# A change to a kernel

A Trainium2 kernel in raw Bass. Each change is traced through the code before it is run; then its result is given, and at the end why.

## The inputs

From the reference program:

~~~python
kernel_name = 'mk_hybrid_d2_jaxref_r8_1fa5bc'
~~~

The reference program's inputs, by name, type and shape:

~~~text
L0_attn_a_x: float32 [32, 256, 128]
L0_attn_a_ln_gamma: float32 [128]
L0_attn_a_ln_beta: float32 [128]
L0_attn_a_in_w_f: float32 [512, 128]
L0_attn_a_conv_w_f: float32 [256, 1, 4]
L0_attn_a_conv_b_f: float32 [256]
L0_attn_a_xp_w_f: float32 [40, 256]
L0_attn_a_dtp_w_f: float32 [256, 8]
L0_attn_a_dtp_b_f: float32 [256]
L0_attn_a_A_log_f: float32 [256, 16]
L0_attn_a_D_f: float32 [256]
L0_attn_a_out_w_f: float32 [128, 256]
L0_attn_a_in_w_b: float32 [512, 128]
L0_attn_a_conv_w_b: float32 [256, 1, 4]
L0_attn_a_conv_b_b: float32 [256]
L0_attn_a_xp_w_b: float32 [40, 256]
L0_attn_a_dtp_w_b: float32 [256, 8]
L0_attn_a_dtp_b_b: float32 [256]
L0_attn_a_A_log_b: float32 [256, 16]
L0_attn_a_D_b: float32 [256]
L0_attn_a_out_w_b: float32 [128, 256]
L0_attn_a_proj_w: float32 [128, 256]
L0_attn_a_proj_b: float32 [128]
L0_attn_b_A: float32 [128, 128]
L0_attn_b_B: float32 [128, 128]
L0_attn_b_C: float32 [128, 128]
L0_attn_b_gamma: float32 [128]
L0_attn_b_beta: float32 [128]
L0_ffn_dw_kernel: float32 [128, 1, 3]
L0_ffn_dw_bias: float32 [128]
L0_ffn_pw_w: float32 [128, 128]
L0_ffn_pw_b: float32 [128]
L0_ffn_router_w: float32 [8, 128]
L0_ffn_router_b: float32 [8]
L0_ffn_expert_w: float32 [8, 128, 128]
L0_ffn_expert_b: float32 [8, 128]
L0_ffn_out_w: float32 [128, 128]
L0_ffn_out_b: float32 [128]
L0_ffn_norm_w: float32 [128]
L0_ffn_ff_down_w: float32 [32, 128]
L0_ffn_ff_down_b: float32 [32]
L0_ffn_ff_up_w: float32 [128, 32]
L0_ffn_ff_up_b: float32 [128]
L1_attn_a_qkv_w: float32 [128, 384]
L1_attn_a_qkv_b: float32 [384]
L1_attn_a_rq_w: float32 [128, 32]
L1_attn_a_rq_b: float32 [32]
L1_attn_a_rkv_w: float32 [128, 64]
L1_attn_a_rkv_b: float32 [64]
L1_attn_a_rout_w: float32 [32, 128]
L1_attn_a_rout_b: float32 [128]
L1_attn_a_out_w: float32 [128, 128]
L1_attn_a_out_b: float32 [128]
L1_attn_a_gl_w: float32 [8, 1]
L1_attn_a_gr_w: float32 [8, 1]
L1_attn_b_Wq: float32 [128, 128]
L1_attn_b_Wk: float32 [128, 128]
L1_attn_b_Wv: float32 [128, 128]
L1_attn_b_Wo: float32 [128, 128]
L1_ffn_ln_gamma: float32 [128]
L1_ffn_ln_beta: float32 [128]
L1_ffn_router_w: float32 [128, 8]
L1_ffn_gate_up_w: float32 [8, 128, 1024]
L1_ffn_down_w: float32 [8, 512, 128]
L1_ffn_shared_gate_up_w: float32 [128, 256]
L1_ffn_shared_down_w: float32 [128, 128]
~~~

## The kernel

This version passes the check below. Parts that the changes do not touch are left out, as marked.

~~~python
from contextlib import ExitStack, contextmanager
import numpy as np
import concourse.bass as bass
from concourse import mybir
F32 = mybir.dt.float32
F32R = mybir.dt.float32r
BF16 = mybir.dt.bfloat16
ALU = mybir.AluOpType
ACT = mybir.ActivationFunctionType
AX_X = mybir.AxisListType.X
D = 128
NSEQ, S = 32, 256
TOK = NSEQ * S
T = 512
SEQ_T = T // S
NT = TOK // T
LEAD = 64
NST = 16
RANK = 8
NE = 8
# ... lines 21 to 39 left out
def layer_norm(nc, stage, mem, src, dst, affine=None, twice=False, residual=None, route=None):
    with ExitStack() as ctx:
# ... lines 42 to 44 left out
        ps_mean = [mem.bank[0], mem.bank[1]]
        ps_var = [mem.bank[2], mem.bank[3]]
        rstd1 = [mem.bank[4], mem.bank[5]]
        rstd = [mem.bank[6], mem.bank[7]]
        (mean_ready, centered, squared, var_ready, log_done, rstd_ready, added, scaled, shifted, logits_ready, logits_read) = ctx.enter_context(
            signals(nc, stage, "mean", "centered", "squared", "var", "log", "rstd", "added", "scaled", "shifted", "logits", "logits_read"))
# ... lines 51 to 61 left out
        def _(pe):
# ... lines 63 to 69 left out
            def logits(t):
# ... lines 71 to 189 left out
def mamba(nc, mem, X, U):
    w = mem.w
    UNITS = 2 * NT
    CHUNK, SLOTS = 2, 4
# ... lines 194 to 199 left out
    with ExitStack() as ctx:
        def sb(name, shape, dt=F32):
            return ctx.enter_context(nc.sbuf_tensor("mamba_" + name, [D, *shape], dt))
# ... lines 203 to 210 left out
        first = sb("first", [T], BF16)
        second = sb("second", [T], BF16)
        parts = sb("parts", [2, T], BF16)
# ... lines 214 to 248 left out
        def _(sp):
# ... lines 250 to 253 left out
            for q in range(UNITS):
# ... lines 255 to 260 left out
                for c in range(CHUNKS):
                    chunk = q * CHUNKS + c
                    sp.wait_ge(bu_ready, CHUNK * (chunk - SLOTS + 1) + LEAD)
                    rows = b_rows[q % 2, c * CHUNK:(c + 1) * CHUNK, :].rearrange("n t -> (n t)")
# ... lines 265 to 269 left out
        def _(pool):
# ... lines 271 to 300 left out
            def drive(q, n):
                J = NST * q + n
# ... lines 303 to 314 left out
            def weigh(J):
                pool.wait_ge(scanned, 2 * J + 2 + LEAD)
                pool.sem_inc(PASSED[0], 1)
                q, n = J // NST, J % NST
                pool.wait_ge(c_landed[q % 2], 16 * (q // 2 + 1) + LEAD)
                pool.sem_inc(PASSED[0], 1)
                c = c_rows[:, q % 2, POOLED_C.index(n), :].unsqueeze(1).to_broadcast([D, 2, T])
                nc.gpsimd.tensor_tensor(bu[:, J % BU, :, :], bu[:, J % BU, :, :], c, ALU.mult).then_inc(weighed_pool, 1)
# ... lines 323 to 325 left out
            for q in range(UNITS):
                more = q + 1 < UNITS
                for n in range(NST):
                    J = NST * q + n
# ... lines 330 to 342 left out
        def _(pe):
# ... lines 344 to 346 left out
            def convolve(q, h, half):
# ... lines 348 to 352 left out
                to = by_seq(work[position["conv", q, h] % 2])
# ... lines 354 to 358 left out
            def project_gate(q, h):
                d = q % 2
                to = by_seq(claim(("gate", q, h)))
                nc.tensor.matmul(to, w["in_" + DIRS[d]][:, 256 + h * 128:256 + (h + 1) * 128], xpad[:, d, :, PAD:PAD + S],
                                 start=True, stop=True).then_inc(work_ready, 1)
            def project_u(q):
                d = q % 2
                to = claim(("xdbl", q, 0))
# ... lines 367 to 371 left out
            def project_dt(q, h):
                to = claim(("dt", q, h))
# ... lines 374 to 400 left out
            def out(q):
                to = claim(("out", q, 0))
# ... lines 403 to 547 left out
        def _(dve):
# ... lines 549 to 557 left out
            def weigh(J):
                dve.wait_ge(c_ready, vector_until[J + 1] + LEAD)
                dve.wait_ge(scanned, 2 * J + 2 + LEAD)
                nc.vector.tensor_tensor(bu[:, J % BU, :, :], bu[:, J % BU, :, :], c_bc.unsqueeze(1).to_broadcast([D, 2, T]), ALU.mult).then_inc(weighed_vector, 1)
# ... lines 562 to 566 left out
            for q in range(UNITS):
                for n in range(NST):
                    J = NST * q + n
# ... lines 570 to 576 left out
SUB = T // 128
NB = TOK // 128
def over_experts(one):
    return one.unsqueeze(2).to_broadcast([128, NB, NE])
class Choice:
    def __init__(self, nc, ctx, stage, mem, logits):
        def sb(name, *shape):
            return ctx.enter_context(nc.sbuf_tensor(stage + "_" + name, [128, *shape], F32))
        self.nc, self.logits = nc, logits
        self.rev = mem.const["rev"].unsqueeze(1).to_broadcast([128, NB, NE])
        self.hits, self.rest = sb("hits", NB, NE), sb("rest", NB, NE)
        self.first, self.second = sb("first", NB, NE), sb("second", NB, NE)
        self.max1, self.max2, self.at1, self.at2 = sb("max1", NB), sb("max2", NB), sb("at1", NB), sb("at2", NB)
        self.power, self.total, self.w1, self.w2 = sb("power", NB), sb("total", NB), sb("w1", NB), sb("w2", NB)
        (self.step, self.gap_ready, self.power_ready) = ctx.enter_context(signals(nc, stage, "step", "gap", "power"))
    def pick(self, dve, n, of, top, at, hit):
        nc, step = self.nc, self.step
        nc.vector.tensor_reduce(top[:, :], of, AX_X, ALU.max).then_inc(step, 1)
        dve.wait_ge(step, n + 1 + LEAD)
        nc.vector.tensor_tensor(self.hits[:, :, :], of, over_experts(top[:, :]), ALU.is_equal).then_inc(step, 1)
        dve.wait_ge(step, n + 2 + LEAD)
        nc.vector.tensor_tensor(self.hits[:, :, :], self.hits[:, :, :], self.rev, ALU.mult).then_inc(step, 1)
        dve.wait_ge(step, n + 3 + LEAD)
        nc.vector.tensor_reduce(at[:, :], self.hits[:, :, :], AX_X, ALU.max).then_inc(step, 1)
        dve.wait_ge(step, n + 4 + LEAD)
        nc.vector.tensor_tensor(hit[:, :, :], self.rev, over_experts(at[:, :]), ALU.is_equal).then_inc(step, 1)
        dve.wait_ge(step, n + 5 + LEAD)
    def vector(self, dve):
        nc, step = self.nc, self.step
# ... lines 606 to 623 left out
        (weighed, done) = ctx.enter_context(signals(nc, stage + "_comb", "weighed", "done"))
# ... lines 625 to 655 left out
        def sb(name, *shape):
            return ctx.enter_context(nc.sbuf_tensor(stage + "_" + name, [D, *shape], F32))
# ... lines 658 to 660 left out
        (zeroed, padded, conv_ready, c_ready, x1_ready, stored, logits_ready, logits_read) = ctx.enter_context(signals(
            nc, stage, "zeroed", "padded", "conv", "c", "x1", "stored", "logits", "logits_read"))
# ... lines 663 to 734 left out
def split_comb(nc, dve, comb, rest, parts, split):
# ... lines 736 to 739 left out
    nc.vector.tensor_copy(parts[:, :, NE:2 * NE], rest).then_inc(split, 1)
    dve.wait_ge(split, 3 + LEAD)
    nc.vector.tensor_tensor(parts[:, :, 2 * NE:3 * NE], rest, parts[:, :, NE:2 * NE], ALU.subtract).then_inc(split, 1)
# ... lines 743 to 748 left out
def l0_experts(nc, stage, mem, U, comb):
    w = mem.w
    PAIRS = NE // 2
    with ExitStack() as ctx:
        def sb(name, *shape, dt=F32):
# ... lines 754 to 768 stand in the diff
        @block.gpsimd
        def _(pool):
# ... lines 771 to 777 stand in the diff
                nc.gpsimd.tensor_tensor(x[:, s, 1, :], U[:, cols(t)], x[:, s, 0, :], ALU.subtract).then_inc(x_ready, 1)
            def tile(t, s, last):
                for p in range(PAIRS):
                    pool.wait_ge(weighed_ready, NE * t + 2 * p + 2 + LEAD)
                    pool.sem_inc(PASSED[0], 1)
                    nc.gpsimd.tensor_tensor(weighed[:, 2 * p, :], weighed[:, 2 * p, :], weighed[:, 2 * p + 1, :], ALU.add).then_inc(paired, 1)
                    if p == 0 and not last:
# ... lines 785 to 790 stand in the diff
            tiles_with_next(pool, tile)
        @block.tensor
        def _(pe):
            def turn(t, s):
                pe.wait_ge(parts_copied, t + 1 + LEAD)
# ... lines 796 to 802 stand in the diff
                    pe.wait_ge(x_ready, t + 1 + LEAD)
                pe.wait_ge(ye_ready, NE * t + e - 1 + LEAD)
                high, low = mem.expert_high[:, e * D:(e + 1) * D], mem.expert_low[:, e * D:(e + 1) * D]
                nc.tensor.matmul(mem.bank[e % 2], high, x[:, s, 0, :], start=True, stop=False)
                nc.tensor.matmul(mem.bank[e % 2], high, x[:, s, 1, :], start=False, stop=False)
                nc.tensor.matmul(mem.bank[e % 2], low, x[:, s, 0, :], start=False, stop=True).then_inc(expert_ready, 1)
            def spread(t, s, e):
# ... lines 810 to 816 stand in the diff
                pe.wait_ge(out_read, t - 1 + LEAD)
                nc.tensor.matmul(mem.bank[4 + s], w["out"], total[:, s, :], start=True, stop=True).then_inc(out_ready, 1)
            def tile(t, s, last):
                for e in range(NE):
                    expert(t, s, e)
                    spread(t, s, e)
# ... lines 823 to 829 left out
        @block.scalar
        def _(act):
# ... lines 832 to 838 stand in the diff
                nc.scalar.activation(x[:, s, 0, :], U[:, cols(t)], ACT.Identity).then_inc(x_high, 1)
            def tile(t, s, last):
                for e in range(NE):
                    act.wait_ge(expert_ready, NE * t + e + 1 + LEAD)
                    act.wait_ge(weighed_ready, NE * t + e - 1 + LEAD)
                    nc.scalar.activation(ye[:, e % 2, :], mem.bank[e % 2], ACT.Silu, bias=w["expert_b"][:, e:e + 1]).then_inc(ye_ready, 1)
# ... lines 845 to 852 left out
        def _(dve):
            def weigh(t, e):
                dve.wait_ge(ye_ready, NE * t + e + 1 + LEAD)
                dve.wait_ge(spread_ready, NE * t + e + 1 + LEAD)
                nc.vector.tensor_tensor(weighed[:, e, :], ye[:, e % 2, :], mem.bank[2 + e % 2], ALU.mult).then_inc(weighed_ready, 1)
# ... lines 858 to 885 left out
def rms_norm(nc, stage, mem, U, weight):
    with ExitStack() as ctx:
        def sb(name, *shape):
            return ctx.enter_context(nc.sbuf_tensor(stage + "_" + name, [D, *shape], F32))
        sq, logv = sb("sq", 2, T), sb("logv", 2, T)
        rstd = [mem.bank[2], mem.bank[3]]
# ... lines 892 to 965 left out
def l0_ffn(nc, stage, mem, X, U):
    with ExitStack() as ctx:
        logits = ctx.enter_context(nc.sbuf_tensor(stage + "_logits", [128, NB, NE], F32))
# ... lines 969 to 976 left out
def rnn(nc, mem, U, H, split):
    w = mem.w
    with ExitStack() as ctx:
# ... lines 980 to 994 left out
        def _(pe):
# ... lines 996 to 998 left out
            def chunk(c, par, more):
                for k in range(STEPS):
# ... lines 1001 to 1003 left out
                    first = isinstance(c, int) and c == 0 and k == 0
# ... lines 1005 to 1040 left out
def project_add(nc, stage, mem, weight, src, dst, bias=None):
# ... lines 1042 to 1068 left out
def recurrent(nc, mem, X, U, split):
    layer_norm(nc, "rnn_ln", mem, X, U)
    with nc.sbuf_tensor("H", [D, TOK], F32) as H:
# ... lines 1072 to 1079 left out
NBLK = 2 * TOK // BLK + NE - 1
ROW = D + 4
QUART = BLK // 128
GU = 2 * F
# ... lines 1084 to 1106 left out
class SplitExperts:
    SLOTS = 3
    def __init__(self, nc, ctx, mem, dram, where):
        self.nc, self.mem, self.dram, self.where = nc, mem, dram, where
        mem.moe, mem.moe_where = dram, where
        mem.shared = ctx.enter_context(nc.sbuf_tensor("shared_parts", [D, 2, 2, 128], F32R))
        mem.shared_down = ctx.enter_context(nc.sbuf_tensor("shared_down", [D, D], F32))
    def allocate(self, ctx):
        nc = self.nc
        self.whole = ctx.enter_context(nc.sbuf_tensor("split_whole", [D, self.SLOTS, GU], F32))
        self.parts = ctx.enter_context(nc.sbuf_tensor("split_parts", [D, self.SLOTS, 2, GU], F32R))
# ... lines 1118 to 1158 left out
            nc.gpsimd.tensor_tensor(self.parts_of(i, 1), self.whole[:, i % SLOTS, 0:self.columns(i)[1]], self.parts_of(i, 0), ALU.subtract).then_inc(self.done, 1)
class Routing:
    pass
# ... lines 1162 to 1168 stand in the diff
    w = mem.w
    PICKED, PLACED = 11, 20
    with ExitStack() as ctx:
        def sb(name, *shape):
            return ctx.enter_context(nc.sbuf_tensor(stage + "_" + name, [128, *shape], F32))
        sq, logv = sb("sq", 2, T), sb("logv", 2, T)
        hits, rest = sb("hits", GB, NE), sb("rest", GB, NE)
        first, second = sb("first", GB, NE), sb("second", GB, NE)
        max1, max2, at2 = sb("max1", GB), sb("max2", GB), sb("at2", GB)
        power, total = sb("power", GB), sb("total", GB)
        chosen, restart, place, running = sb("chosen", NE, GB), sb("restart", NE, GB), sb("place", NE, GB), sb("running", NE, GB)
        slots, seen, base = sb("slots", 2, GB), sb("seen", NE), sb("base", NE)
        past = sb("past", NE, CHUNKS_OF)
        counts, needed, ends, starts, ones = sb("counts", NE), sb("needed", NE), sb("ends", NE), sb("starts", NE), sb("ones", NE)
        open_, begun = sb("open", NBLK, NE), sb("begun", NBLK, NE)
        expert, begin, held, chunk = sb("of_block", NBLK), sb("begin", NBLK), sb("held", NBLK), sb("chunk", NBLK)
        ps_mean, ps_var, rstd, small = [mem.bank[0], mem.bank[1]], [mem.bank[2], mem.bank[3]], mem.bank[4], mem.bank[5]
        (mean_ready, centered, squared, var_ready, log_done, rstd_ready, scaled, shifted, logits_ready, step, gap_ready, power_ready, counted, prefixed,
         small_read, made, slots_ready, meta_ready, rows_turned, rows_taken, summed, planned) = ctx.enter_context(signals(
             nc, stage, "mean", "centered", "squared", "var", "log", "rstd", "scaled", "shifted", "logits", "step", "gap", "power", "counted", "prefixed",
             "small_read", "made", "slots", "meta", "rows_turned", "rows_taken", "summed", "planned"))
        block = ctx.enter_context(nc.Block())
        by_token = lambda ap: ap.rearrange("p e j -> p j e")
# ... lines 1192 to 1197 stand in the diff
            return (t - 4) // GT if t >= 4 and t % GT == 0 and (t - 4) // GT < NG else None
        @block.gpsimd
        def _(pool):
            nc.gpsimd.memset(restart[:, :, :], 1.0).then_inc(made, 1)
            nc.gpsimd.memset(ones[:, :], 1.0).then_inc(made, 1)
            nc.gpsimd.memset(seen[:, :], 0.0).then_inc(made, 1)
# ... lines 1204 to 1206 left out
            nc.gpsimd.tensor_copy(plan.sent[:, :, D + 3], w["rows"]).then_inc(made, 1)
            pool.wait_ge(made, 5 + LEAD)
            pool.sem_inc(PASSED[0], 1)
            for t in range(FRONT):
                pool.wait_ge(rows_taken, t + 1 + LEAD)
                pool.sem_inc(PASSED[0], 1)
                pool.wait_ge(slots_ready, t // GT + 1 + LEAD)
                pool.sem_inc(PASSED[0], 1)
                pool.wait_ge(meta_ready, t // GT + 1 + LEAD)
                pool.sem_inc(PASSED[0], 1)
                plan.scatter(t)
        @block.tensor
        def _(pe):
            def mean(t):
                pe.wait_ge(centered, t - 1 + LEAD)
                nc.tensor.matmul(ps_mean[t % 2], mem.avg, src[:, cols(t)], start=True, stop=True).then_inc(mean_ready, 1)
            def var(t):
                pe.wait_ge(squared, t + 1 + LEAD)
                pe.wait_ge(log_done, t - 1 + LEAD)
                nc.tensor.matmul(ps_var[t % 2], mem.avg, sq[:, t % 2, :], start=True, stop=True).then_inc(var_ready, 1)
            def turn_rows(t):
                pe.wait_ge(shifted, t + 1 + LEAD)
                pe.wait_ge(rows_taken, t - 1 + LEAD)
                for j in range(SUB):
                    at = t * T + j * 128
                    last = nc.tensor.transpose(mem.bank[6 + t % 2][:, j * 128:(j + 1) * 128], dst[:, at:at + 128], mem.ident)
# ... lines 1233 to 1260 stand in the diff
            pe.wait_ge(small_read, NG + LEAD)
            nc.tensor.matmul(small[:, 0:NE], w["all"], seen[:, :], start=True, stop=True).then_inc(summed, 1)
        @block.scalar
        def _(act):
            def square(t):
                act.wait_ge(centered, t + 1 + LEAD)
                act.wait_ge(var_ready, t - 1 + LEAD)
                nc.scalar.activation(sq[:, t % 2, :], dst[:, cols(t)], ACT.Square).then_inc(squared, 1)
            def rsqrt(t):
                act.wait_ge(var_ready, t + 1 + LEAD)
                nc.scalar.activation(logv[:, t % 2, :], ps_var[t % 2], ACT.Ln, bias=mem.eps2, scale=1.0 + EPS).then_inc(log_done, 1)
                act.wait_ge(log_done, t + 1 + LEAD)
                act.wait_ge(scaled, t + LEAD)
                nc.scalar.activation(rstd, logv[:, t % 2, :], ACT.Exp, scale=-0.5).then_inc(rstd_ready, 1)
            def take_rows(t):
                act.wait_ge(rows_turned, t + 1 + LEAD)
                nc.scalar.activation(plan.sent[:, t * SUB:(t + 1) * SUB, 0:D], mem.bank[6 + t % 2].rearrange("p (s d) -> p s d", s=SUB),
                                     ACT.Identity).then_inc(rows_taken, 1)
            def raise_gap(g):
                act.wait_ge(gap_ready, g + 1 + LEAD)
                nc.scalar.activation(power[:, :], power[:, :], ACT.Exp).then_inc(power_ready, 1)
            nc.scalar.preload_act_table_set(LN_AND_EXP)
            square(0)
            for t in range(NT + 3):
                if t + 1 < NT:
# ... lines 1286 to 1295 stand in the diff
                dve.wait_ge(mean_ready, t + 1 + LEAD)
                nc.vector.tensor_tensor(dst[:, cols(t)], src[:, cols(t)], ps_mean[t % 2], ALU.subtract).then_inc(centered, 1)
            def scale(t):
                dve.wait_ge(rstd_ready, t + 1 + LEAD)
                dve.wait_ge(squared, t + 1 + LEAD)
                nc.vector.scalar_tensor_tensor(dst[:, cols(t)], dst[:, cols(t)], affine[0], rstd, ALU.mult, ALU.mult).then_inc(scaled, 1)
                dve.wait_ge(scaled, t + 1 + LEAD)
                nc.vector.tensor_scalar(dst[:, cols(t)], dst[:, cols(t)], affine[1], None, ALU.add).then_inc(shifted, 1)
            def pick(n, of, top, at, hit):
                nc.vector.tensor_reduce(top, of, AX_X, ALU.max).then_inc(step, 1)
                dve.wait_ge(step, n + 1 + LEAD)
                nc.vector.tensor_tensor(hits[:, :, :], of, over_e(top), ALU.is_equal).then_inc(step, 1)
                dve.wait_ge(step, n + 2 + LEAD)
                nc.vector.tensor_tensor(hits[:, :, :], hits[:, :, :], rev, ALU.mult).then_inc(step, 1)
                dve.wait_ge(step, n + 3 + LEAD)
                nc.vector.tensor_reduce(at, hits[:, :, :], AX_X, ALU.max).then_inc(step, 1)
# ... lines 1312 to 1323 stand in the diff
                nc.vector.tensor_tensor(power[:, :], max2[:, :], max1[:, :], ALU.subtract).then_inc(gap_ready, 1)
                nc.vector.tensor_tensor(by_token(chosen[:, :, :]), first[:, :, :], second[:, :, :], ALU.add).then_inc(step, 1)
                dve.wait_ge(made, 5 + LEAD)
                dve.wait_ge(step, n + 12 + LEAD)
# ... lines 1328 to 1335 stand in the diff
                nc.vector.tensor_tensor(place[:, :, :], place[:, :, :], base[:, :].unsqueeze(2).to_broadcast([128, NE, GB]), ALU.add).then_inc(step, 1)
                dve.wait_ge(step, n + 16 + LEAD)
                nc.vector.tensor_tensor(first[:, :, :], first[:, :, :], by_token(place[:, :, :]), ALU.mult).then_inc(step, 1)
                nc.vector.tensor_tensor(second[:, :, :], second[:, :, :], by_token(place[:, :, :]), ALU.mult).then_inc(step, 1)
                dve.wait_ge(step, n + 17 + LEAD)
                nc.vector.tensor_reduce(slots[:, 0, :], first[:, :, :], AX_X, ALU.add).then_inc(step, 1)
                dve.wait_ge(step, n + 18 + LEAD)
                nc.vector.tensor_reduce(slots[:, 1, :], second[:, :, :], AX_X, ALU.add).then_inc(step, 1)
                dve.wait_ge(step, n + PLACED + LEAD)
                nc.vector.tensor_copy(plan.slots[:, :, subs], slots[:, :, :]).then_inc(slots_ready, 1)
            def weight(g):
                subs = slice(g * GB, (g + 1) * GB)
                dve.wait_ge(power_ready, g + 1 + LEAD)
                nc.vector.tensor_scalar(total[:, :], power[:, :], 1.0, None, ALU.add).then_inc(planned, 1)
                dve.wait_ge(planned, 2 * g + 1 + LEAD)
                nc.vector.reciprocal(plan.sent[:, subs, D], total[:, :]).then_inc(planned, 1)
                dve.wait_ge(planned, 2 * g + 2 + LEAD)
                nc.vector.tensor_tensor(plan.sent[:, subs, D + 1], power[:, :], plan.sent[:, subs, D], ALU.mult).then_inc(meta_ready, 1)
            def plan_blocks():
                n = 2 * NG
                over_blocks = lambda of_e: of_e.unsqueeze(1).to_broadcast([128, NBLK, NE])
                ordinals = w["blocks"].unsqueeze(2).to_broadcast([128, NBLK, NE])
                dve.wait_ge(summed, 1 + LEAD)
                nc.vector.tensor_copy(counts[:, :], small[:, 0:NE]).then_inc(planned, 1)
                dve.wait_ge(planned, n + 1 + LEAD)
                starts_of = w["starts"].unsqueeze(1).to_broadcast([128, NE, CHUNKS_OF])
                nc.vector.tensor_tensor(past[:, :, :], counts[:, :].unsqueeze(2).to_broadcast([128, NE, CHUNKS_OF]), starts_of, ALU.is_gt).then_inc(planned, 1)
                dve.wait_ge(planned, n + 2 + LEAD)
                nc.vector.tensor_reduce(needed[:, :], past[:, :, :], AX_X, ALU.add).then_inc(planned, 1)
                dve.wait_ge(planned, n + 3 + LEAD)
                nc.vector.tensor_tensor_scan(ends[:, :], ones[:, :], needed[:, :], 0.0, ALU.mult, ALU.add).then_inc(planned, 1)
                dve.wait_ge(planned, n + 4 + LEAD)
                nc.vector.tensor_tensor(starts[:, :], ends[:, :], needed[:, :], ALU.subtract).then_inc(planned, 1)
                nc.vector.tensor_tensor(open_[:, :, :], over_blocks(ends[:, :]), ordinals, ALU.is_le).then_inc(planned, 1)
                dve.wait_ge(planned, n + 6 + LEAD)
                nc.vector.tensor_tensor(begun[:, :, :], over_blocks(starts[:, :]), ordinals, ALU.is_le).then_inc(planned, 1)
                nc.vector.tensor_reduce(expert[:, :], open_[:, :, :], AX_X, ALU.add).then_inc(planned, 1)
                dve.wait_ge(planned, n + 8 + LEAD)
                nc.vector.tensor_tensor(begun[:, :, :], begun[:, :, :], open_[:, :, :], ALU.subtract).then_inc(planned, 1)
                nc.vector.tensor_scalar(expert[:, :], expert[:, :], float(NE - 1), None, ALU.min).then_inc(planned, 1)
                dve.wait_ge(planned, n + 10 + LEAD)
                nc.vector.tensor_tensor(open_[:, :, :], begun[:, :, :], over_blocks(starts[:, :]), ALU.mult).then_inc(planned, 1)
                nc.vector.tensor_tensor(begun[:, :, :], begun[:, :, :], over_blocks(counts[:, :]), ALU.mult).then_inc(planned, 1)
                dve.wait_ge(planned, n + 12 + LEAD)
                nc.vector.tensor_reduce(begin[:, :], open_[:, :, :], AX_X, ALU.add).then_inc(planned, 1)
                nc.vector.tensor_reduce(held[:, :], begun[:, :, :], AX_X, ALU.add).then_inc(planned, 1)
                dve.wait_ge(planned, n + 14 + LEAD)
                nc.vector.tensor_tensor(chunk[:, :], w["blocks"], begin[:, :], ALU.subtract).then_inc(planned, 1)
                dve.wait_ge(planned, n + 15 + LEAD)
                nc.vector.scalar_tensor_tensor(plan.limit[:, :], chunk[:, :], -float(BLK), held[:, :], ALU.mult, ALU.add)
                nc.vector.tensor_scalar(chunk[:, :], chunk[:, :], float(CHUNKS_OF - 1), None, ALU.min).then_inc(planned, 1)
                dve.wait_ge(planned, n + 16 + LEAD)
                nc.vector.scalar_tensor_tensor(plan.block[:, :], expert[:, :], float(CHUNKS_OF), chunk[:, :], ALU.mult, ALU.add)
                nc.vector.tensor_copy(plan.expert[:, :], expert[:, :])
                nc.vector.tensor_scalar(plan.mark[:, :], expert[:, :], -1.0, float(NE), ALU.mult, ALU.add)
# ... lines 1391 to 1404 stand in the diff
    G = len(chunks)
    results, parts_dram = mem.scratch["results"], mem.scratch["gate_up"]
    blocks_of_pairs = mem.scratch["pairs"].rearrange("(n r) c -> n r c", r=BLK)
    with ExitStack() as ctx:
        def sb(name, *shape, dt=F32):
            return ctx.enter_context(nc.sbuf_tensor(stage + "_" + name, [D, *shape], dt))
# ... lines 1411 to 1690 left out
def l1_ffn(nc, stage, mem, X, U, out=None):
    with ExitStack() as ctx:
        plan = Routing()
        plan.sent = ctx.enter_context(nc.sbuf_tensor(stage + "_sent", [128, NB, ROW], F32))
        plan.slots = ctx.enter_context(nc.sbuf_tensor(stage + "_slots", [128, 2, NB], mybir.dt.uint32))
        plan.mark = ctx.enter_context(nc.sbuf_tensor(stage + "_mark", [128, NBLK], F32))
        plan.limit = ctx.enter_context(nc.sbuf_tensor(stage + "_limit", [128, NBLK], F32))
        plan.expert = ctx.enter_context(nc.sbuf_tensor(stage + "_expert", [128, NBLK], mybir.dt.int32))
        plan.block = ctx.enter_context(nc.sbuf_tensor(stage + "_block", [128, NBLK], mybir.dt.int32))
        plan.scattered = ctx.enter_context(from_zero(nc, stage + "_scattered", *"0123"))
# ... lines 1701 to 1705 left out
        plan.scatter = scatter
        l1_front(nc, stage + "_front", mem, X, U, (mem.w["l1_gamma"], mem.w["l1_beta"]), plan)
        l1_experts(nc, stage + "_moe", mem, X, U, plan, out)
HEADS, HD = 16, 8
LHEADS, LD = 4, 32
LAT = 64
POOLED = S // LAT
QB = 2
SCALE = float(HD) ** -0.5
class GateMix:
    def __init__(self, mem):
        self.mem = mem
    def allocate(self, nc, ctx, stage):
        def sb(name, *shape):
            return ctx.enter_context(nc.sbuf_tensor(stage + "_" + name, [128, *shape], F32))
        self.nc = nc
        self.lat = sb("lat_tile", 2, T)
        self.both = sb("both", QB, 2, D)
# ... lines 1724 to 1733 left out
        tile, at = s // 4, s % 4 * 128
# ... lines 1735 to 1744 left out
        nc, both = self.nc, self.both[:, s % QB, :, :]
# ... lines 1746 to 1763 left out
    def finish(self, dve, s, heads_ready):
        nc, z, both = self.nc, self.z[:, s % QB, :], self.both[:, s % QB, :, :]
# ... lines 1766 to 1768 left out
        nc.vector.tensor_tensor(by_head, by_head, z.unsqueeze(2).to_broadcast([128, HEADS, HD]), ALU.mult).then_inc(self.scaled, 1)
        dve.wait_ge(self.scaled, s + 1 + LEAD)
        nc.vector.tensor_tensor(both[:, 0, :], both[:, 0, :], both[:, 1, :], ALU.add).then_inc(heads_ready, 1)
G, GH = 4, 4
# ... lines 1773 to 1775 left out
STEPS_A = NSEQ * QB
T_LAG, O_LAG = 2, 3
def stacked_attention(nc, stage, mem, U, rope, masks, seeds, valid=None, mix=None):
    w = mem.w
    dram = mem.scratch["qk"]
# ... lines 1781 to 1787 stand in the diff
        whole = sb("whole", 2, T) if rope else None
        v = sb("v", VR, SUB, HEADS * (HD + 1) + WIDE - HD - 1)
        q_st = sb("q_st", 2, G, T, dt=F32R)
# ... lines 1791 to 1795 left out
        powers = sb("powers", PT, GH * 128)
        sums = sb("sums", 2, G * 128)
        inverse = sb("inverse", 2, G, GH)
        (work_ready, work_read, hi_ready, lo_ready, turned_ready, whole_ready, v_stored, cleared, bd_cleared, st_cleared, kst_cleared, rows_stored, s_ready, s_read, q_max_ready, q_bd_ready,
         t_ready, seeded, powers_ready, weighed, sums_ready, tok_ready, inverted, masked, heads_ready) = ctx.enter_context(signals(
# ... lines 1801 to 1809 left out
        S_BANK, T_BANK, O_BANK = (0, 1), (2, 3), (4, 6)
# ... lines 1811 to 1870 left out
        def _(sp):
# ... lines 1872 to 1875 left out
            def spread(name, to, tile, landed):
                for i in range(GH):
                    for part in range(PARTS):
                        rows = dram[tile % 2, source(name, part), 32 * i:32 * i + 32, :].rearrange("(g j) t -> j g t", g=G)
# ... lines 1880 to 1889 left out
            def spread_diagonal(b):
                if b >= 2:
                    sp.wait_ge(s_read, s_number(2 * (b - 2) + 1, 7) + 1 + LEAD)
                for i in range(GH):
                    for part in range(PARTS):
                        rows = dram[b // 2 % 2, source("k", part), 32 * i:32 * i + 32, b % 2 * S:b % 2 * S + S].rearrange("(g j) t -> j g t", g=G)
# ... lines 1896 to 1971 left out
        def _(pe):
# ... lines 1973 to 1997 left out
            def scores(s, k):
# ... lines 1999 to 2007 left out
                to = mem.bank[S_BANK[number % 2]].rearrange("p (h k) -> p h k", h=n)
# ... lines 2009 to 2018 left out
            def scores_turned(s, k):
# ... lines 2020 to 2026 left out
                to = mem.bank[T_BANK[number % 2]].rearrange("p (h q) -> p h q", h=GH)
# ... lines 2028 to 2038 left out
            def weigh(s, k):
                b, qb = place(s)
                tile, in_b, _ = in_tile(s)
                g, c = t_units(s)[k]
                number = t_number(s, k)
                if k == 0:
                    pe.wait_ge(sums_ready, s - 1 + LEAD)
                    pe.wait_ge(v_stored, tile + 1 + LEAD)
                pe.wait_ge(powers_ready, number + 1 + LEAD)
                for i in range(GH):
                    at = (GH * i + g) * (HD + 1)
                    last = nc.tensor.matmul(mem.psum[32 * i:32 * i + WIDE, O_BANK[s % 2], g * 128:(g + 1) * 128],
                                            v[:, tile % VR, in_b * QB + c, at:at + WIDE], powers[:, number % PT, i * 128:(i + 1) * 128],
                                            start=(c == 0), stop=(c == qb), skip_group_check=True)
                last.then_inc(weighed, 1)
            def turn_sums(s):
# ... lines 2055 to 2057 left out
                for g in range(G):
                    last = nc.tensor.transpose(tok[:, g * 128:(g + 1) * 128], sums[:, s % 2, g * 128:(g + 1) * 128], mem.ident)
# ... lines 2060 to 2062 left out
            pending = []
            for s in range(LAST):
                for part, ks in enumerate(quarters(s)):
                    for k in ks:
                        if k < len(s_units(s)):
                            scores(s, k)
                        if k < len(t_units(s - T_LAG)):
                            scores_turned(s - T_LAG, k)
# ... lines 2071 to 2078 stand in the diff
                        use_work(use)
        @block.scalar
        def _(act):
            def high(name, tile):
                a = "qk".index(name)
                act.wait_ge(rows_stored, 16 * tile + LEAD)
                if rope:
                    act.wait_ge(whole_ready, 2 * tile + a + 1 + LEAD)
                    act.sem_inc(PASSED[0], 1)
                    nc.scalar.activation(qk[:, a, 0, :], whole[:, a, :], ACT.Identity).then_inc(hi_ready, 1)
                else:
                    act.wait_ge(work_ready, taken((name, tile)) + LEAD)
                    nc.scalar.activation(qk[:, a, 0, :], bank_of((name, tile)), ACT.Identity, bias=w["qk_b"][:, a:a + 1]).then_inc(hi_ready, 1)
# ... lines 2092 to 2114 left out
            for i in range(GH):
                for part in range(PARTS):
                    rows = dram[0, source("k", part), 32 * i:32 * i + 32, 0:S].rearrange("(g j) t -> j g t", g=G)
# ... lines 2118 to 2141 left out
        def _(dve):
# ... lines 2143 to 2155 left out
            def take_v(tile):
# ... lines 2157 to 2159 left out
                to = v[:, tile % VR, :, 0:HEADS * (HD + 1)].rearrange("p a (h e) -> p a h e", h=HEADS)[:, :, :, 0:HD]
# ... lines 2161 to 2251 left out
def latent_attention(nc, mem, U):
    w = mem.w
    NLAT = NSEQ * LAT
    with ExitStack() as ctx:
        def sb(name, *shape, dt=F32):
            return ctx.enter_context(nc.sbuf_tensor("lat_" + name, [128, *shape], dt))
# ... lines 2258 to 2269 left out
        rows = sb("out_rows", 2, T)
# ... lines 2271 to 2276 left out
        T_BANK = (3, 4)
# ... lines 2278 to 2316 left out
        def _(pe):
# ... lines 2318 to 2331 left out
            def scores(u):
# ... lines 2333 to 2338 left out
                to = s_bank.rearrange("p (a h k) -> p a h k", a=QB, h=LHEADS)
# ... lines 2340 to 2351 left out
            def scores_turned(u):
                pe.wait_ge(q_bd_ready, u + 1 + LEAD)
                for qb in range(QB):
                    pe.wait_ge(powers_ready, 2 * u + qb - 1 + LEAD)
                    to = mem.psum[0:LAT, T_BANK[qb], :].rearrange("p (h q) -> p h q", h=LHEADS)
# ... lines 2357 to 2359 left out
            def weigh(u):
                pe.wait_ge(sums_ready, u + LEAD)
                if u == 0:
                    pe.wait_ge(v_stored, 2 + LEAD)
                    pe.wait_ge(cleared, 2 + LEAD)
                pe.wait_ge(powers_ready, 2 * u + 2 + LEAD)
                for qb in range(QB):
                    for i in range(LHEADS):
                        last = nc.tensor.matmul(o_bank[32 * i:32 * i + HD + 1, qb * 128:(qb + 1) * 128], v[0:LAT, u, i, :],
                                                powers[0:LAT, (2 * u + qb) % 4, i * 128:(i + 1) * 128], start=True, stop=True, skip_group_check=True)
                last.then_inc(weighed, 1)
# ... lines 2371 to 2612 left out
def attention_masks():
    q, k = np.arange(128)[:, None], np.arange(128)[None, :]
    latent = np.concatenate([np.arange(LAT)[None, :] < (q + qb * 128) // POOLED for qb in range(QB)], axis=1)
    seen = np.stack([k <= q, k < q, (k >= q) & (k >= 1), latent, k >= q, k > q], axis=1)
# ... lines 2617 to 2634 left out
def pack(parts):
    where, at = {}, 0
# ... lines 2637 to 2640 left out
    for name, a in parts.items():
        rows, lo, hi = where[name]
# ... lines 2643 to 2647 left out
def program(nc, x_in, consts, consts16, packs, scratch, out):
    with ExitStack() as ctx:
        mem = Memory()
        PASSED[:] = [nc.alloc_semaphore("waits_passed")]
        mem.psum = ctx.enter_context(nc.psum_tensor("psum", [D, 8, T], F32))
        mem.bank = [mem.psum[:, b, :] for b in range(8)]
        X = ctx.enter_context(nc.sbuf_tensor("X", [D, TOK], F32))
        U = ctx.enter_context(nc.sbuf_tensor("U", [D, TOK], F32))
        held, const = load_weights(nc, ctx, "consts", consts[0], consts[1])
        mem.ident, mem.avg = const["ident"], const["avg"]
        mem.eps, mem.eps2, mem.one = const["eps"], const["eps2"], const["one"]
        mem.zero, mem.w, mem.const = const["zero"], {}, const
# ... lines 2660 to 2685 left out
        mem.ident16, mem.masks, mem.one_hot = held16[:, 0, :], held16[:, 1:7, :], held16[:, 7, :]
        mem.sel = held16[:, 7, NE:NE + 2 * NST]
# ... lines 2688 to 2714 left out
        split = SplitExperts(nc, ctx, mem, *packs["l1_moe"])
# ... lines 2716 to 2730 left out
def kernel(**inputs):
# ... lines 2732 to 2753 left out
    scratch = {
        "pairs": nc.dram_tensor("pairs", (NE * TOK, ROW), F32).ap(),
        "b_rows": nc.dram_tensor("b_rows", (2, 2 * NST, T), F32).ap(),
# ... lines 2757 to 2764 left out
~~~

## The check

Each version is built for the chip and then run in the instruction-level simulator with its race detector on. The run must end, and the outputs must be finite and agree with the reference within bounds. A version can fail by a data race, a semaphore race, a deadlock, NaN or inf, wrong values, a read of memory that it has not written, or a refusal by the build. The simulator fills memory that was never written with NaN and refuses most reads of bytes that still belong to an earlier tile.

## Change 1, to the kernel above

~~~diff
--- before.py
+++ after.py
@@ -754,15 +754,15 @@
             return ctx.enter_context(nc.sbuf_tensor(stage + "_" + name, [D, *shape], dt))
         rest = sb("rest", NB, NE)
         parts = sb("parts", NB, 3 * NE, dt=BF16)
-        tile_parts = sb("tile_parts", SUB, 3 * NE, dt=BF16)
+        tile_parts = sb("tile_parts", SUB, 128, dt=BF16)
         rows = sb("rows", 2, T, dt=BF16)
         x = sb("x", 2, 2, T, dt=F32R)
         ye = sb("ye", 2, T)
         weighed = sb("weighed", NE, T)
         total = sb("total", 2, T)
-        (split, parts_copied, turned, rows_ready, x_high, x_ready, ye_ready, expert_ready, spread_ready, weighed_ready, paired, summed,
+        (blank, split, parts_copied, turned, rows_ready, x_high, x_ready, ye_ready, expert_ready, spread_ready, weighed_ready, paired, summed,
          out_ready, out_read) = ctx.enter_context(signals(
-             nc, stage, "split", "parts_copied", "turned", "rows", "x_high", "x", "ye", "expert", "spread", "weighed", "paired",
+             nc, stage, "blank", "split", "parts_copied", "turned", "rows", "x_high", "x", "ye", "expert", "spread", "weighed", "paired",
              "summed", "out", "out_read"))
         block = ctx.enter_context(nc.Block())
         SUMS = PAIRS - 1
@@ -771,7 +771,7 @@
             def copy_parts(t):
                 pool.wait_ge(turned, t + LEAD)
                 pool.sem_inc(PASSED[0], 1)
-                nc.gpsimd.tensor_copy(tile_parts[:, :, :], parts[:, bass.ds(t * SUB, SUB), :]).then_inc(parts_copied, 1)
+                nc.gpsimd.tensor_copy(tile_parts[:, :, 0:3 * NE], parts[:, bass.ds(t * SUB, SUB), :]).then_inc(parts_copied, 1)
             def x_low(t, s):
                 pool.wait_ge(x_high, t + 1 + LEAD)
                 pool.sem_inc(PASSED[0], 1)
@@ -785,6 +785,8 @@
                         copy_parts(t + 1)
                     if p == 1 and not last:
                         x_low(t + 1, 1 - s)
+            nc.gpsimd.memset(tile_parts[:, :, :], 0.0).then_inc(blank, 1)
+            pool.wait_ge(blank, 1 + LEAD)
             pool.wait_ge(split, 4 + LEAD)
             copy_parts(0)
             x_low(0, 0)
@@ -796,7 +798,7 @@
                 pe.wait_ge(rows_ready, t + LEAD)
                 pe.sem_inc(PASSED[0], 1)
                 for j in range(SUB):
-                    last = nc.tensor.matmul(mem.bank[6][0:3 * NE, j * 128:(j + 1) * 128], tile_parts[:, j, :], mem.ident16, start=True, stop=True)
+                    last = nc.tensor.matmul(mem.bank[6][:, j * 128:(j + 1) * 128], tile_parts[:, j, :], mem.ident16, start=True, stop=True)
                 last.then_inc(turned, 1)
             def expert(t, s, e):
                 if e == 0:
@@ -810,7 +812,7 @@
                 pe.wait_ge(rows_ready, t + 1 + LEAD)
                 pe.wait_ge(weighed_ready, NE * t + e - 1 + LEAD)
                 pe.sem_inc(PASSED[0], 1)
-                nc.tensor.matmul(mem.bank[2 + e % 2], mem.one_hot[0:3 * NE, e:e + 1].to_broadcast([3 * NE, 128]), rows[0:3 * NE, s, :],
+                nc.tensor.matmul(mem.bank[2 + e % 2], mem.one_hot[:, e:e + 1].to_broadcast([D, 128]), rows[:, s, :],
                                  start=True, stop=True).then_inc(spread_ready, 1)
             def project(t, s):
                 pe.wait_ge(summed, SUMS * (t + 1) + LEAD)
@@ -832,7 +834,7 @@
             def take_rows(t, s):
                 act.wait_ge(turned, t + 1 + LEAD)
                 act.wait_ge(spread_ready, NE * (t - 1) + LEAD)
-                nc.scalar.activation(rows[0:3 * NE, s, :], mem.bank[6][0:3 * NE, :], ACT.Identity).then_inc(rows_ready, 1)
+                nc.scalar.activation(rows[:, s, :], mem.bank[6], ACT.Identity).then_inc(rows_ready, 1)
             def take_x_high(t, s):
                 act.wait_ge(expert_ready, NE * (t - 1) + LEAD)
                 act.sem_inc(PASSED[0], 1)
@@ -1162,7 +1164,7 @@
 GT = 2
 GB = GT * SUB
 NG = NT // GT
-FRONT = 6
+FRONT = 7
 SCATTERS = 4
 CHUNKS_OF = TOK // BLK
 def l1_front(nc, stage, mem, src, dst, affine, plan):
@@ -1192,6 +1194,10 @@
         flat = lambda ap: ap.rearrange("p e j -> p (e j)")
         over_e = lambda one: one.unsqueeze(2).to_broadcast([128, GB, NE])
         rev = mem.const["rev"].unsqueeze(1).to_broadcast([128, GB, NE])
+        HALF = 256
+        def prefixes(g):
+            at = g % 2 * HALF + GB * NE
+            return small[:, at:at + NE]
         def picked_at(t):
             return (t - 3) // GT if t >= 3 and t % GT == 1 and (t - 3) // GT < NG else None
         def weighted_at(t):
@@ -1233,28 +1239,28 @@
                 last.then_inc(rows_turned, 1)
             def logits(t):
                 pe.wait_ge(shifted, t + 1 + LEAD)
-                pe.wait_ge(small_read, t // GT + LEAD)
+                pe.wait_ge(small_read, t // GT - 1 + LEAD)
                 for j in range(SUB):
-                    at, to = t * T + j * 128, (t % GT * SUB + j) * NE
+                    at, to = t * T + j * 128, t // GT % 2 * HALF + (t % GT * SUB + j) * NE
                     last = nc.tensor.matmul(small[:, to:to + NE], dst[:, at:at + 128], w["l1_router"], start=True, stop=True)
                 last.then_inc(logits_ready, 1)
             def prefix(g):
                 pe.wait_ge(counted, g + 1 + LEAD)
                 pe.wait_ge(made, 5 + LEAD)
-                to = small[:, GB * NE:GB * NE + NE]
+                to = prefixes(g)
                 nc.tensor.matmul(to, w["before"], running[:, :, GB - 1], start=True, stop=False)
                 nc.tensor.matmul(to, w["all"], seen[:, :], start=False, stop=True).then_inc(prefixed, 1)
             mean(0)
             mean(1)
-            for t in range(NT + 2):
+            for t in range(NT + 3):
                 if t + 2 < NT:
                     mean(t + 2)
                 if t < NT:
                     var(t)
                 if 1 <= t <= NT:
                     turn_rows(t - 1)
-                if picked_at(t) is not None:
-                    prefix(picked_at(t))
+                if weighted_at(t) is not None:
+                    prefix(weighted_at(t))
                 if 1 <= t <= NT:
                     logits(t - 1)
             pe.wait_ge(step, PLACED * NG + LEAD)
@@ -1286,10 +1292,10 @@
                     square(t + 1)
                 if t < NT:
                     rsqrt(t)
-                if picked_at(t) is not None:
-                    raise_gap(picked_at(t))
                 if 1 <= t <= NT:
                     take_rows(t - 1)
+                if weighted_at(t) is not None:
+                    raise_gap(weighted_at(t))
         @block.vector
         def _(dve):
             def center(t):
@@ -1312,12 +1318,15 @@
                 dve.wait_ge(step, n + 4 + LEAD)
                 nc.vector.tensor_tensor(hit[:, :, :], rev, over_e(at), ALU.is_equal).then_inc(step, 1)
                 dve.wait_ge(step, n + 5 + LEAD)
-            def choose(g):
+            def logits_of(g):
+                return small[:, g % 2 * HALF:g % 2 * HALF + GB * NE].rearrange("p (j e) -> p j e", j=GB)
+            def choose_first(g):
+                subs = slice(g * GB, (g + 1) * GB)
+                dve.wait_ge(logits_ready, GT * (g + 1) + LEAD)
+                pick(PLACED * g, logits_of(g), max1[:, :], plan.sent[:, subs, D + 2], first)
+            def choose_second(g):
                 n = PLACED * g
-                subs = slice(g * GB, (g + 1) * GB)
-                logits = small[:, 0:GB * NE].rearrange("p (j e) -> p j e", j=GB)
-                dve.wait_ge(logits_ready, GT * (g + 1) + LEAD)
-                pick(n, logits, max1[:, :], plan.sent[:, subs, D + 2], first)
+                logits = logits_of(g)
                 nc.vector.scalar_tensor_tensor(rest[:, :, :], first[:, :, :], -1e30, logits, ALU.mult, ALU.add).then_inc(step, 1)
                 dve.wait_ge(step, n + 6 + LEAD)
                 pick(n + 6, rest[:, :, :], max2[:, :], at2[:, :], second)
@@ -1328,8 +1337,11 @@
                 nc.vector.tensor_tensor_scan(flat(running[:, :, :]), flat(restart[:, :, :]), flat(chosen[:, :, :]), 0.0, ALU.mult, ALU.add).then_inc(counted, 1)
                 dve.wait_ge(counted, g + 1 + LEAD)
                 nc.vector.tensor_tensor(place[:, :, :], running[:, :, :], chosen[:, :, :], ALU.subtract).then_inc(step, 1)
+            def put(g):
+                n = PLACED * g
+                subs = slice(g * GB, (g + 1) * GB)
                 dve.wait_ge(prefixed, g + 1 + LEAD)
-                nc.vector.tensor_tensor(base[:, :], small[:, GB * NE:GB * NE + NE], w["regions"], ALU.add).then_inc(step, 1)
+                nc.vector.tensor_tensor(base[:, :], prefixes(g), w["regions"], ALU.add).then_inc(step, 1)
                 nc.vector.tensor_tensor(seen[:, :], seen[:, :], running[:, :, GB - 1], ALU.add).then_inc(step, 1)
                 dve.wait_ge(step, n + 14 + LEAD)
                 dve.sem_inc(small_read, 1)
@@ -1391,14 +1403,18 @@
             center(0)
             center(1)
             for t in range(NT + 3):
-                if weighted_at(t) is not None:
-                    weight(weighted_at(t))
                 if t + 2 < NT:
                     center(t + 2)
+                if picked_at(t) is not None:
+                    choose_first(picked_at(t))
+                if weighted_at(t) is not None:
+                    put(weighted_at(t))
                 if t < NT:
                     scale(t)
                 if picked_at(t) is not None:
-                    choose(picked_at(t))
+                    choose_second(picked_at(t))
+                if weighted_at(t) is not None:
+                    weight(weighted_at(t))
             plan_blocks()
 def l1_experts(nc, stage, mem, X, U, plan, out=None):
     chunks = [("shared", t, 0) for t in range(NT)] + [("block", b, c) for b in range(NBLK) for c in range(CH)]
@@ -1781,7 +1797,7 @@
     with ExitStack() as ctx:
         def sb(name, *shape, dt=F32):
             return ctx.enter_context(nc.sbuf_tensor(stage + "_" + name, [128, *shape], dt))
-        PT = 4
+        PT = 6
         VR = 3
         qk = sb("qk", 2, 2, T, dt=F32R)
         turned = sb("rope", 2, 2, T) if rope else None
@@ -2071,8 +2087,9 @@
                             pending.append((s - T_LAG, k))
                         if k == 0 and 1 <= s <= STEPS_A:
                             turn_max(s - 1)
-                        while len(pending) > (2 if s < STEPS_A + T_LAG else 0):
-                            weigh(*pending.pop(0))
+                        if len(pending) > 3 or s >= STEPS_A + T_LAG:
+                            for _ in range(2 if s < STEPS_A + T_LAG else len(pending)):
+                                weigh(*pending.pop(0))
                     if part == 2 and 0 <= s - O_LAG < STEPS_A:
                         turn_sums(s - O_LAG)
                     for use in work_uses(s, part):
~~~

### Trace

1. The hunks in order.
- l0_experts buffers: `tile_parts` goes from [4, 24] to [4, 128] bf16, and a `blank` semaphore is added.
- `copy_parts`: writes columns 0:24 only.
- Pool prologue: memset of `tile_parts`, then a wait on `blank`.
- `turn`: the matmul writes all 128 partitions of bank 6.
- `spread`: contracts over 128 rows of `one_hot` and `rows`.
- `take_rows` (l0): copies all of bank 6.
- `FRONT` 6 to 7.
- l1_front: `HALF = 256`, `prefixes(g)`; bank 5 (`small`) is used in two column halves.
- PE: the `logits` wait is relaxed by one group, `prefix` moves to `weighted_at`, the loop runs to NT+3.
- ACT: `raise_gap` moves to `weighted_at`, after `take_rows`.
- DVE: `choose` is split into `choose_first`, `choose_second`, `put`; the loop is reordered.
- stacked_attention: `PT` 4 to 6; `weigh` is popped in pairs.

2. l0 blanking. Are columns 24..127 written before PE reads them? `memset(tile_parts[:, :, :], 0.0).then_inc(blank, 1)` is followed by `pool.wait_ge(blank, 1 + LEAD)`, then the copy, whose `parts_copied` is what `turn` awaits. Later copies touch only 0:24, so the zeros persist. The wait also covers the rule that Pool program order does not bind its cores.

3. l0 matmuls. `tile_parts[:, j, :]` is [128,128] bf16 and `ident16` is bf16, giving a [128,128] fp32 output at column j*128. Four of them fill bank 6, which fits 512 columns. Rows 24..127 come out zero. `take_rows` copies 128x512 into bf16. In `spread`, zero rows meet `one_hot` rows 24..127, part of the loaded `held16[:, 7, :]`. A finite constant times zero adds nothing. The loading lines are left out, but `sel` lies in the same slice. The old waits on `turned`, `rows_ready` and `spread_ready` cover the wider extents.

4. `FRONT = 7`. Scatter t=6 waits for `rows_taken` 7, `slots_ready` 4 and `meta_ready` 4. All are produced by the front block, `slots_ready` and `meta_ready` by t=10 on DVE, with nothing there waiting back on Pool's scatters. The remaining scatters are in left-out lines.

5. Step counts on DVE, g=0 (n=0). `choose_first` gives 1..5. `choose_second` gives 6 for `rest`, 7..11 for the second pick, 12 for `chosen`, 13 for `place`. `put` gives 14 and 15 for `base` and `seen`, 16 for the place add, 17 and 18 for the products, 19 and 20 for the reductions. PLACED is 20, so g=1 starts at 20. The order is choose_first(0) and choose_second(0) at t=3, put(0) and weight(0) at t=4, choose_first(1) at t=5, so the numbers never interleave. The last group has picked_at(17)=7 and weighted_at(18)=7; every loop reaches 18. `power` is consumed by weight(g) before choose_second(g+1) overwrites it. `first` and `second` are free again after step 20.

6. Can the new order deadlock? At t=4, put(0) precedes scale(4) and waits for prefix(0). PE at t=4 first runs mean(6), needing center(4); var(4), needing square(4) from ACT t=3; and turn_rows(3), needing scale(3) and take_rows(1). prefix(0) needs `counted` 1 from t=3. None of these needs DVE work after put(0). ACT's raise_gap(0) needs `gap_ready` 1 from t=3, and weight(0) comes after it. At t=18 only prefix(7), raise_gap(7), put(7) and weight(7) remain. No cycle closes.

7. Bytes of `small`. Group g writes columns g%2*256 up to +64, with the prefix at +64..72. Group 2 reuses half 0 after `small_read` 2//1-style counting: t=4 gives 4//2-1 = 1, which is put(0). Since choose_second(0) finished before put(0), no byte is overwritten early. The prefix pair, start=True then start=False, is consecutive on PE, so another `start=True` cannot clear its bits in between.

8. Bank of `small`. Both halves are in `mem.bank[5]`, one 2 KiB bank: 512 fp32 columns, halves at 0 and 256. Is every DVE read of bank 5 ordered against every PE write to it? The Trainium skill's page on PSUM says two engines on the same bank and quadrant at once collide, even at disjoint columns, and that guarding must be by bank rather than by address. First trip: choose_first(0) waits for `logits_ready` 2 and then reduces columns 0..63. logits(2), issued by PE at t=3, waits for `shifted` 3 (scale(2), in DVE's t=2) and `small_read` 2//2-1 = 0, already met. It writes columns 256..287 on all 128 partitions. var(3) and turn_rows(2) before it wait on `squared`, `log_done`, `shifted` and `rows_taken`; none depends on choose_first(0). In the other direction, choose_first(0) waits only for logits(0) and logits(1). Nothing orders the pair.

9. Does a second pair exist? At t=4 PE issues prefix(0) and directly after it logits(3), which waits for `shifted` 4 and `small_read` 0. `shifted` 4 came from scale(3), before choose_second(0), whose `counted` released the prefix; both waits are already satisfied. DVE wakes on `prefixed` 1 and reads `prefixes(0)` at columns 64..71 for `base`. logits(3) writes columns 288..319 of the same bank at that moment. Middle trip g=3: put(3) at t=10 reads bank 5 while logits(9) needs only `small_read` 3, given by put(2). The same overlap recurs. The old wait `small_read, t // GT` held all of group g+1 until group g's last read, so the relaxed count removes the only bank guard. The pair is unordered in every trip up to the last group.

10. Attention. `powers` gains 2*512*4 = 4096 bytes per partition; the total cannot be formed from the printed lines. Pending runs 1, 2, 3, 4→2, 3, 4→2. At most three weighs are held when the next turned scores are issued, so with PT=6 a powers slot waits for weigh n-6, already issued. The printed allocation and PE index use `PT`; the ACT write's wait is left out.

11. Does `turn_sums(s - O_LAG)` find its weighs issued? Steps have even unit counts, so two of step s-3 remain at the start of s. The second append of step s-2 makes four and pops both, before part 2. The tail at s ≥ 66 still empties `pending` in the same place. No cycle.

12. Weighing. The l0 changes, step numbers and pending queue close. The fault met is the half-bank double buffering of bank 5: PE writes logits(2) while DVE may reduce group 0's logits, and logits(3) runs beside the `base` read. Values would probably be right if only bytes were compared, since the columns are disjoint, so the doubt is whether the detector judges by bank; the check names a PSUM bank conflict among data races. The forecast is a data race there, with the unseen space total a small second risk.

Verdict before the run: it fails with a data race (chance of passing: 35 in 100).

### Result

The version failed with a data race.

~~~text
PsumBankConflict: PSUM bank conflict (core 0): PE WRITE(psum) and the earlier DVE READ(psum) both use PSUM bank 5, partitions 0-31, and nothing orders them: the earlier instruction is DVE instruction #3671 and engine PE is only synchronized with DVE instructions through #3669.
Prior Instruction I-38095 : DVE TensorReduce wait:S[ffn3_front_logits]>=66 out=[dt.float32@ffn3_front_max1_set:[[8, 128], [1, 8]]] in=[dt.float32@psum_set+2560:[[4096, 128], [8, 8], [1, 8]]] op=AluOpType.max axis=AxisListType.X  update:S[ffn3_front_step]++1
Current Instruction I-37635 :  PE Matmult wait:S[ffn3_front_small_read]>=64 out=[dt.float32@psum_set+2816:[[4096, 128], [1, 8]]] in=[dt.float32@weights_l1_norm4_set+2:[[393, 128], [1, 8]], dt.float32@U_set+1024:[[8192, 128], [1, 128]]] start_tensor_calc=True stop_tensor_calc=True tile_size=(128, 128) tile_position=(0, 0) 
~~~

## Trying a fix

Steps 8 and 9: `ffn3_front_logits>=66` with `max1` marks `choose_first(0)`'s reduce (DVE #3671); PE's write at column 2816, behind `ffn3_front_small_read>=64`, is `logits(2)`. All banks are taken, so waits must supply order: even `t` after the `rest` read, odd `t` after the `base` read.

~~~diff
--- before.py
+++ after.py
@@ -1240,5 +1240,6 @@
             def logits(t):
                 pe.wait_ge(shifted, t + 1 + LEAD)
-                pe.wait_ge(small_read, t // GT - 1 + LEAD)
+                pe.wait_ge(small_read, (t + 1) // GT - 1 + LEAD)
+                pe.wait_ge(step, PLACED * (t // GT - 1) + 6 + LEAD)
                 for j in range(SUB):
                     at, to = t * T + j * 128, t // GT % 2 * HALF + (t % GT * SUB + j) * NE
~~~

`logits(2)` now waits for step 6, the last read of group 0's logits; `logits(3)` waits for `small_read` 1, given after the `base` read. `prefix(0)` stands before `logits(3)` on PE, and `choose_second(0)` needs only `var(3)` and earlier PE work, so no cycle closes; later groups repeat this. The `step` increments stay ordered on DVE. The main risk is a second fault in later stages or left-out lines, such as the attention queue. Chance of passing: 84 in 100.

The patched version passed the check.

The run confirms order for both pairs of steps 8 and 9 under this check; the patched version was not run on a chip. "so waits must supply order" is false: rows turned through bank 6 alone would free bank 7. The patch cures the fault, but gives up writing the next group's logits beside these reads. Its `step` wait adds nothing at odd `t`, and the column split by `HALF` is now unneeded.

## Why change 1 failed

Order between two engines in PSUM goes by bank and quadrant, not by columns, as the Trainium skill's PSUM page says. Before the change, `small_read, t // GT + LEAD` held `logits(2)` until `choose(0)`, which then held the lines now in `put`, had read group 0's prefix. By that page a chip would be harmed too: an overlap raises PSUM_COLLISION and mostly gives the reader wrong data.

The trace in hindsight. Step 8 decided it, naming the exact pair and the wait that is met from the start. The recounts hold: steps 1 to 20 per group, `picked_at(17)` and `weighted_at(18)` both 7, `logits(9)` needing `small_read` 3. The result settles step 12's doubt whether the detector judges by bank. Step 12 also says that the check names a PSUM bank conflict among data races; the check as printed lists a data race and does not name a bank conflict. Step 9's second pair, the `base` read beside `logits(3)`, is real in the code but not named by the message; the patched version orders it by the raised `small_read` count. Steps 3, 10 and 11 rested partly on left-out lines: the contents of `one_hot`, the ACT wait for `powers`, and `quarters` and `t_units`. The patched version keeps those edits, so they pass this check together, though no run tested them alone.

To carry over. When a PSUM buffer is double-buffered by splitting one bank by columns, check that every access by one engine to either half is ordered against every access by another engine to the same bank and quadrant, reads included, because PSUM must be guarded by bank and quadrant, not by column.
